# A change to a kernel

A Trainium2 kernel in raw Bass. Each change is traced through the code before it is run; then its result is given, and at the end why.

## The inputs

From the reference program:

~~~python
kernel_name = 'mk_adaln_d1_jaxref_r4_c7d84d'
~~~

The reference program's inputs, by name, type and shape:

~~~text
L0_attn_x: float32 [2, 2048, 256]
L0_attn_Wqkv: float32 [256, 256]
L0_attn_temp: float32 [16, 1]
L0_attn_Wout: float32 [256, 256]
L0_attn_bout: float32 [256]
L0_ffn_g1: float32 [256]
L0_ffn_g2: float32 [256]
L0_ffn_Wq: float32 [256, 256]
L0_ffn_Wkc: float32 [64, 256]
L0_ffn_Wvc: float32 [64, 256]
L0_ffn_Wo: float32 [256, 256]
L0_ffn_Wr: float32 [8, 256]
L0_ffn_expert_bias: float32 [8]
L0_ffn_sW1: float32 [256, 256]
L0_ffn_sW2: float32 [256, 256]
L0_ffn_sW3: float32 [256, 256]
L0_ffn_eW1: float32 [8, 256, 256]
L0_ffn_eW2: float32 [8, 256, 256]
L0_ffn_eW3: float32 [8, 256, 256]
L0_c: float32 [2, 256]
L0_wmod: float32 [256, 1536]
~~~

## The kernel

This version passes the check below. Parts that the changes do not touch are left out, as marked.

~~~python
from contextlib import ExitStack
import concourse.bass as bass
from concourse import mybir
ALU = mybir.AluOpType
ACT = mybir.ActivationFunctionType
F32 = mybir.dt.float32
F32R = mybir.dt.float32r
I32 = mybir.dt.int32
AX = mybir.AxisListType.X
P = 128
D = 256
NB = 2
NT = 16
S = 2048
NE = 8
# ... lines 16 to 70 left out
class Banks:
    def __init__(self):
        self.n, self.turn, self.count = 0, 0, {"a": 0, "v": 0}
        self.bank, self.pe, self.out, self.prev, self.held = {}, {}, {}, {}, {}
    def add(self, job, ring):
# ... lines 76 to 84 left out
def spread(todo, a, b):
    return [(a + (b - a) * i / len(todo), j) for i, j in enumerate(todo)]
def staged(n, names, *args):
    k = len(names)
    return [(name, *args, i - s) for i in range(n + k - 1) for s, name in enumerate(names) if 0 <= i - s < n]
def pairs(todo, n):
    return [tuple(todo[i:i + n]) for i in range(0, len(todo), n)]
def max_jobs(bh, qb):
    return ([("max_mm", bh, qb, i, c) for i in range(4) for c in range(4)]
# ... lines 94 to 101 stand in the diff
    return staged(NT, ("rl_scale", "rl_turn", "rl_mm"), b)
def route_jobs(b, n):
    return pairs([("choose", b)] * 20, n) + pairs([("count", b)] + [("place", b)] * 24, n)
def scatter_jobs(b):
    return [("scatter", b, i) for i in range(NT)]
def split_jobs(ex):
    return [("split_up", ex, 0), ("split_up", ex, 1), ("split_down", ex)]
def combine_jobs(b):
    return [tuple(([("gather", b * NT + i)] if i < NT else [])
                  + ([("finish", b * NT + i - NG + 1)] if i >= NG - 1 else [])) for i in range(NT + NG - 1)]
def flat(todo):
    return [x for j in todo for x in (j if isinstance(j[0], tuple) else [j])] if todo else []
def loop_order():
    slots = {(gs, part): [] for gs in range(NGS) for part in range(4)}
    maxima = []
# ... lines 117 to 129 stand in the diff
        if bh == 1:
            todo += spread(nx[:NT], 44, 92)
        if bh == 2:
            todo += spread(nx[NT:], 2, 50) + spread([("k_mm", 1, c) for c in range(4)], 54, 92)
# ... lines 134 to 140 stand in the diff
        if bh == 6:
            todo += [(30, ("load_w", NE)), (30, ("load_w", 0))] + spread(rl[18:42], 4, 92)
        if bh == 7:
            todo += spread(rl[42:], 4, 16) + spread(route_jobs(0, 2), 18, 60) + spread(scatter_jobs(0), 60, 92)
            todo += spread(split_jobs(NE), 4, 40)
        todo = sorted(todo, key=lambda x: x[0])
        for i in range(NSTEP):
            gs = bh * NSTEP + i
            for part in range(3):
                if part == 0 and gs + 1 < NGS and i == NSTEP - 1:
                    slots[gs, 3] += [j for _, j in todo]
                    todo = []
                while todo and todo[0][0] <= 3 * i + part:
                    slots[gs, part].append(todo.pop(0)[1])
    return {k: flat(v) for k, v in slots.items()}
TILES = ([(None, i) for i in range(NT)] + [(0, i) for i in range(NTI)] + [(1, i) for i in range(NTI)]
         + [(None, NT + i) for i in range(NT)])
# ... lines 158 to 168 stand in the diff
    for s in range(-2, NTL + 2):
        todo += [(n, list(made)) for at, n, made in side if at == s]
        order[s] = []
        for n, left in todo:
            for _ in range(min(int(n * (s + 1)) - int(n * s), len(left))):
                order[s].append(left.pop(0))
    order[NTL + 2] = [j for _, left in todo for j in left]
# ... lines 176 to 179 left out
    def wait_ge(self, sem, value):
        if self.had.get(sem.num, 0) < value:
            self.engine.wait_ge(sem, value)
            self.had[sem.num] = value
# ... lines 184 to 187 left out
def build(nc, I, out):
    with ExitStack() as ctx:
        _build(nc, ctx, I, out)
def _build(nc, ctx, I, out):
    named = {}
    def sem(name):
        if name not in named:
            named[name] = ctx.enter_context(nc.semaphore(name))
        return named[name]
    def sb(name, shape, dt=F32, c=None):
        return (c or ctx).enter_context(nc.sbuf_tensor(name, shape, dt))
# ... lines 199 to 210 stand in the diff
    tri = sb("tri", [P, 2, P])
    ebB = sb("ebB", [P, NE])
    pri = sb("pri", [P, NE])
    thr = sb("thr", [1, NTI])
    wr = sb("wr", [P, 2, NE])
    r_l = sb("r_l", [P, NT, NE])
    r_q = sb("r_q", [P, NT, NE])
    r_M = sb("r_M", [P, NE, NT])
    r_c = r_q[:, :, :].rearrange("p t e -> p (t e)").rearrange("p (e t) -> p e t", e=NE)
    r_e = sb("r_e", [P, 6, NE])
    r_i = sb("r_i", [P, NE], I32)
    with ExitStack() as c:
# ... lines 223 to 236 left out
    W = []
# ... lines 238 to 254 left out
    W.append(sb("w1", [P, 2, 2, S]))
    wT, w2T = [w[:, 0, :, :] for w in W], [w[:, 1, :, :] for w in W]
    c3 = ExitStack()
    VH = sb("VH", [P, NB * NT, 65], F32R, c=c3)
# ... lines 259 to 266 stand in the diff
    c1 = ExitStack()
    x = sb("x", [P, NB * NT, D], c=c1)
    rows = sb("rows", [P, NB, 3, D], c=c1)
    st = sb("st", [P, 4, 6], c=c1)
    mv = sb("mv", [P, NB * NT, 2], c=c1)
    sd = sb("sd", [P, NB * NT], c=c1)
    rs = sb("rs", [P, NB * NT], c=c1)
    nm = sb("nm", [P, NB * NT], c=c1)
    xn = sb("xn", [P, NXN, 4, D], c=c1)
    cT = sb("cT", [P, 2, NB], c=c1)
    sil = sb("sil", [P, 2, NB], c=c1)
# ... lines 278 to 283 stand in the diff
    wouts = sb("wouts", [P, 2, NB, D], c=c1)
    mask = sb("mask", [P, 2, 16], c=c1)
    tempB = sb("tempB", [P, 16], c=c1)
    LB = sb("LB", [P, 2, NB, 16], c=c1)
    ssq = sb("ssq", [P, 2, NB, 4], c=c1)
    n2 = sb("n2", [P, 2, NB], c=c1)
    piS = sb("piS", [P, 2, NB, 4], c=c1)
    dS = sb("dS", [P, 2, NB, 4], c=c1)
    cf = sb("cf", [P, 2, NB, 3], c=c1)
    lT = sb("lT", [16, 2, 512], c=c1)
    le = sb("le", [P, NB, NT, 16], c=c1)
    lm = sb("lm", [P, NB, NT, 3], c=c1)
    hT = X2[:, 0:8, :].rearrange("p a d -> p (a d)").rearrange("p (r c n) -> p r c n", r=2, c=2)
    silB = X2[:, 8:10, :].rearrange("p c (b n) -> p c b n", b=NB)
    gtmp = X2[:, 10:12, :]
    piE = X2[:, NT:NT + 8, :].rearrange("p (r t) d -> p r t d", r=2)
    piT = X2[:, NT + 8:2 * NT, :].rearrange("p a d -> p (a d)").rearrange("p (r c n) -> p r c n", r=2, c=2)
    junk = sb("junk", [P, 512], c=c1)
    wmod = W[1][:, :, :, :].rearrange("p a c n -> p (a c n)")[:, 0:12 * D].rearrange("p (c n) -> p c n", c=2)
    c1.close()
    QA2 = sb("QA2", [P, S], F32R, c=c3)
# ... lines 305 to 315 stand in the diff
    qaf = [q.bitcast(F32) for q in QA]
    vhf = VH[:, :, :].bitcast(F32)
    phf = PH[:, :, :].bitcast(F32)
    c3.close()
    wh = sb("wh", [P, NE, 2, 768], F32R)
    wl = sb("wl", [P, NE, 2, 768], F32R)
    xhf = xh[:, :, :, :].bitcast(F32)
    hhf = hh[:, :, :, :].bitcast(F32)
    xo = nxT[:, 1, 1024:2048].rearrange("p (s d) -> p s d", d=D)
    sx = xo[:, 0:NSX, :]
# ... lines 326 to 331 stand in the diff
    banks = Banks()
    for job in FRONT:
        banks.add(job, [0, 1, 2, 3, 4, 5, 6, 7])
    front = dict(banks.count, pe=banks.n)
    for gs in range(NGS):
        for part in (3, 0, 1, 2):
            for job in LOOP[gs, part]:
                banks.add(job, [5, 6, 7])
    loop = dict(banks.count, pe=banks.n)
    banks.turn = 0
    for s in range(-2, NTL + 3):
        for job in TAIL[s]:
            banks.add(job, [2, 7])
    def out_of(w, key):
        reader, value = banks.out[key]
        w.wait_ge(sem("act_out" if reader == "a" else "dve_out"), value)
    def pe_of(w, key):
        w.wait_ge(sem("pe_use"), banks.pe[key])
    def front_done(w):
        w.wait_ge(sem("pe_use"), front["pe"])
        w.wait_ge(sem("act_out"), front["a"])
        w.wait_ge(sem("dve_out"), front["v"])
        w.wait_ge(sem("h2"), 8)
        w.wait_ge(sem("x2"), 8)
        w.wait_ge(sem("ql"), 8)
        w.wait_ge(sem("qd"), 8)
        w.wait_ge(sem("kb"), 4)
        w.wait_ge(sem("xp"), 8)
# ... lines 360 to 368 stand in the diff
        w.wait_ge(sem("av"), 2 * NGS)
    def experts_free(w):
        w.wait_ge(sem("qk"), NGS)
    def q_free(w, bh):
        if bh < 2:
            pe_of(w, ("oproj", 1, 7, 0))
# ... lines 375 to 378 left out
    def k_free(w, b):
        if b == 0:
            pe_of(w, ("oproj", 0, 7, 0))
        else:
            front_done(w)
    def low_done(w, gs):
        w.wait_ge(sem("pl"), gs + 1)
# ... lines 386 to 395 left out
    def keys_free(w):
        w.wait_ge(sem("qk"), 4 * NSTEP)
        pe_of(w, ("max_mm", 3, 3, 3, 3, 0))
# ... lines 399 to 411 left out
    def xn_free(w, k):
        if 3 <= k < 11:
            pe_of(w, ("turn", k - 3, 1))
        elif k >= 11:
            w.wait_ge(sem("ssq2"), k - 10)
    block = ctx.enter_context(nc.Block())
    @block.sync
    def _(sp):
        w = Once(sp)
        def load_x(g):
# ... lines 422 to 440 stand in the diff
            k = order.index(ex) + 2
            if k < len(order):
                load_w(order[k])
        def fetch(s):
# ... lines 445 to 454 left out
            sp.dma_start(xg[:, q, :], xbuf[g][i * P:i * P + P, :]).then_inc(sem(f"d_xg{q}"), 16)
        def gather(n):
# ... lines 457 to 463 left out
            sp.dma_start(xo[:, s, :], tokens(x1d, b)[:, i, :]).then_inc(sem(f"d_xo{s}"), 16)
        def finish(n):
            b, i = n // NT, n % NT
            added(w, n)
            sp.dma_start(tokens(out, b)[:, i, :], X2[:, n, :]).then_inc(sem("d_out"), 16)
        sp.dma_start(ident[:, :], I["ident"]).then_inc(sem("d_ident"), 16)
        sp.dma_start(cT[:, :, :], I["cT"].rearrange("(c p) b -> p c b", p=P)).then_inc(sem("d_c"), 16)
        load_x(0)
        wms = I["wmod"].rearrange("(c p) n -> p c n", p=P)
        sp.dma_start(wmod[:, :, 0:512], wms[:, :, 0:512]).then_inc(sem("d_wm0"), 16)
        load_x(1)
        load_x(2)
        sp.dma_start(wmod[:, :, 512:1536], wms[:, :, 512:1536]).then_inc(sem("d_wm1"), 16)
# ... lines 477 to 482 left out
        sp.dma_start(woa[:, :, :], I["woA"]).then_inc(sem("d_woa"), 16)
        w.wait_ge(sem("zero"), 1)
        for b in range(NB):
            zv = xbuf[b].rearrange("(n p a) d -> n p a d", p=P, a=3)
            for n in range(NTI // 3):
                sp.dma_start(zv[n], bc(zero, 3, 1)).then_inc(sem("d_zero"), 16)
        for gs in range(NGS):
# ... lines 490 to 498 left out
    def _(act):
        w = Once(act)
        def silu():
            w.wait_ge(sem("d_c"), 16)
            act.activation(sc[:, :, :], cT[:, :, :], ACT.Exp, scale=-1.0).then_inc(sem("sil_e"), 1)
# ... lines 504 to 518 left out
        def project(g):
            b, cols = g // 4, slice(g % 4 * 512, g % 4 * 512 + 512)
# ... lines 521 to 529 left out
        def logits(b, g):
# ... lines 531 to 534 left out
            act.activation(lT[:, r, :], PS[0:16, k, :], ACT.Copy).then_inc(sem("act_out"), 1)
        def turn_logits(b, g):
            ts = slice(4 * g, 4 * g + 4)
            out_of(w, ("turn_logits", b, g, 0))
            act.activation(le[:, b, ts, :], le[:, b, ts, :], ACT.Exp).then_inc(sem("le"), 1)
        def spread_pi(b, g):
# ... lines 541 to 544 left out
            act.activation(piE[:, r, :, :].rearrange("p t (h d) -> p (t h) d", d=16),
                           bc(le[:, b, 4 * g:4 * g + 4, :].rearrange("p t h -> p (t h)"), 16, 2),
                           ACT.Copy).then_inc(sem("pi_e"), 1)
# ... lines 548 to 575 left out
        def nx_turn(b, i):
# ... lines 577 to 579 left out
            act.activation(nxT[:, :, i * P:i * P + P], PS[:, k, 0:256].rearrange("p (c n) -> p c n", c=2),
                           ACT.Copy).then_inc(sem("act_out"), 1)
        def k_mm(b, c):
            k, cols = banks.bank["k_mm", b, c, 0], slice(c * 512, c * 512 + 512)
            pe_of(w, ("k_mm", b, c, 0))
            k_free(w, b)
            act.activation(KA[b][:, cols], PS[:, k, :], ACT.Copy).then_inc(sem("ka"), 1)
        def v_mm(b, c):
# ... lines 588 to 590 left out
            act.activation(VH[:, n:n + 4, 0:64], PS[:, k, 0:256].rearrange("p (t d) -> p t d", d=64),
                           ACT.Copy).then_inc(sem("vh"), 1)
        def q_mm(b, pair, c):
            k, n = banks.bank["q_mm", b, pair, c, 0], 4 * (2 * b + pair) + c
            pe_of(w, ("q_mm", b, pair, c, 0))
            if n:
                w.wait_ge(sem("ql"), 2 * n)
            act.activation(qst[:, :], PS[:, k, :], ACT.Copy).then_inc(sem("act_out"), 1)
        def q_hi(b, pair, c):
            cols = slice(c * 512, c * 512 + 512)
            out_of(w, ("q_mm", b, pair, c, 0))
            for j in range(2):
                bh, r = 4 * b + 2 * pair + j, slice(64 * j, 64 * j + 64)
                q_free(w, bh)
                act.activation(QA[bh % 3][r, cols], qst[r, :], ACT.Copy).then_inc(sem("qh"), 1)
        def exp(gs):
            bk = 2 * (gs % 2)
# ... lines 608 to 633 stand in the diff
            act.activation(nx[:, 0, :], X2[:, n, :], ACT.Square, accum_out=ssq2[:, n:n + 1]).then_inc(sem("norm"), 1)
        def norm_root(b):
            ts = slice(b * NT, b * NT + NT)
            w.wait_ge(sem("norm"), NT * (b + 1))
            w.wait_ge(sem("nx"), NT * (b + 1))
            act.activation(rs2[:, ts], ssq2[:, ts], ACT.Sqrt, bias=eps[:, 1:2], scale=1.0 / D).then_inc(sem("norm_r"), 1)
        def rl_turn(b, i):
            k = banks.bank["rl_turn", b, i, 0]
            pe_of(w, ("rl_turn", b, i, 0))
# ... lines 643 to 647 left out
            act.activation(xT[:, i % 2, :, :], PS[:, k, 0:256].rearrange("p (c n) -> p c n", c=2),
                           ACT.Copy).then_inc(sem("act_out"), 1)
        def chooser(b):
            for step in range(20):
                if step == 2:
                    w.wait_ge(sem("r_sub"), b + 1)
                    act.activation(r_q[:, :, :], r_l[:, :, :], ACT.Exp).then_inc(sem("r_exp"), 1)
                if step == 17:
                    w.wait_ge(sem("r_gap"), b + 1)
                    act.activation(rm[:, 5, :], rm[:, 5, :], ACT.Exp).then_inc(sem("r_gexp"), 1)
# ... lines 658 to 669 left out
        def split_down(ex):
            k = order.index(ex)
            hi = wsh if ex == NE else wh[:, ex, :, :]
            act.activation(hi[:, :, 512:768], wst[:, k % 2, :, 512:768], ACT.Copy).then_inc(sem("w_hi"), 1)
        def fetch(s):
# ... lines 675 to 681 left out
            act.activation(xg[:, s % NXG, :], X2[:, i, :], ACT.Copy, scale=rs2[:, i:i + 1]).then_inc(sem("xg"), 1)
        def split_x(s):
# ... lines 684 to 687 left out
            act.activation(xh[:, s % 3, :, :], PS[:, 0, 0:256].rearrange("p (c n) -> p c n", c=2),
                           ACT.Copy).then_inc(sem("xh"), 1)
# ... lines 690 to 694 left out
        def split_h(s):
# ... lines 696 to 698 left out
            act.activation(hh[:, s % 3, :, :], PS[:, 1, 0:256].rearrange("p (c n) -> p c n", c=2),
                           ACT.Copy).then_inc(sem("hh"), 1)
        def down(s):
# ... lines 702 to 708 left out
            act.activation(yo[:, r, :], PS[:, 5 + s % 2, 0:256], ACT.Copy).then_inc(sem("yo"), 1)
# ... lines 710 to 713 left out
        act.dma_start(wr[:, :, :], I["wrT"].rearrange("(c p) n -> p c n", p=P)).then_inc(sem("d_wr"), 16)
        act.dma_start(ebB[:, :], I["ebias"].unsqueeze(0).to_broadcast([P, NE])).then_inc(sem("d_eb"), 16)
        act.dma_start(pri[:, :], I["pri"].unsqueeze(0).to_broadcast([P, NE])).then_inc(sem("d_pri"), 16)
# ... lines 717 to 720 left out
        act.dma_start(tempB[:, :], I["temp"].rearrange("h o -> o h").to_broadcast([P, 16])).then_inc(sem("d_tp"), 16)
        act.dma_start(wout[:, :, :], I["woutT"].rearrange("(c p) n -> p c n", p=P)).then_inc(sem("d_wo"), 16)
        act.dma_start(boutB[:, :], I["bout"].unsqueeze(0).to_broadcast([P, D])).then_inc(sem("d_bo"), 16)
# ... lines 724 to 733 left out
        for gs in range(NGS):
# ... lines 735 to 759 left out
    def _(dve):
        w = Once(dve)
        own = sem("dve_own")
        made = [0]
        def mark(ins):
            ins.then_inc(own, 1)
            made[0] += 1
        def silu():
# ... lines 768 to 772 left out
            dve.tensor_tensor(sil[:, :, :], sc[:, :, :], cT[:, :, :], ALU.mult).then_inc(sem("sil"), 1)
            w.wait_ge(sem("sil"), 1)
            dve.tensor_copy(silB[:, :, :, :], bc(sil[:, :, :], P, 3)).then_inc(sem("sil_b"), 1)
        def mod_cols():
# ... lines 777 to 780 left out
            dve.tensor_scalar_add(modc[:, 1, :, :], pm[:, 1, :, :], 1.0).then_inc(sem("dve_out"), 1)
# ... lines 782 to 786 left out
        def mod_rows(b, n):
            k = banks.bank["mod_rows", b, n, 0]
            pe_of(w, ("mod_rows", b, n, 0))
            if n == 0:
# ... lines 791 to 793 left out
                dve.tensor_copy(rows[:, b, 1, :], PS[:, k, D:512]).then_inc(sem("dve_out"), 1)
                w.wait_ge(sem("d_bo"), 16)
                w.wait_ge(own, made[0])
                dve.tensor_tensor(gab[:, b, :], rows[:, b, 0, :], boutB[:, :], ALU.mult).then_inc(sem("gab"), 1)
            else:
                dve.tensor_scalar_add(rows[:, b, 2, :], PS[:, k, 0:D], 1.0)
                away(PS[:, k, D:512]).then_inc(sem("dve_out"), 1)
                out_of(w, ("mod_rows", b, n, 0))
                dve.scalar_tensor_tensor(gb[:, b, :], gtmp[:, 0, :], -1.0, gtmp[:, 1, :], ALU.add,
                                         ALU.mult).then_inc(sem("rows"), 1)
# ... lines 804 to 828 left out
        def project(g):
            b, cols = g // 4, slice(g % 4 * 512, g % 4 * 512 + 512)
            for oc in range(2):
# ... lines 832 to 837 left out
                dve.tensor_copy(wT[b][:, oc, cols], PS[:, k, :]).then_inc(sem("wcopy" if oc else "dve_out"), 1)
# ... lines 839 to 861 left out
        def turn_logits(b, g):
            k, ts = banks.bank["turn_logits", b, g, 0], slice(4 * g, 4 * g + 4)
            pl = PS[:, k, 0:64].rearrange("p (t h) -> p t h", h=16)
# ... lines 865 to 867 left out
            dve.tensor_tensor(le[:, b, ts, :], pl, bc(lm[:, b, ts, 0], 16, 2), ALU.subtract).then_inc(sem("dve_out"), 1)
        def softmax(b, g):
# ... lines 870 to 875 left out
            dve.tensor_tensor(le[:, b, ts, :], le[:, b, ts, :], bc(lm[:, b, ts, 2], 16, 2),
                              ALU.mult).then_inc(sem("pi"), 1)
        def dots(b, g):
            r, cols = g % 2, slice(g * 512, g * 512 + 512)
# ... lines 880 to 886 left out
        def fold(b):
# ... lines 888 to 890 left out
            w.wait_ge(sem("rows"), 2)
# ... lines 892 to 910 left out
        def oproj(b, i):
# ... lines 912 to 914 left out
            dve.tensor_tensor(x[:, n:n + 2, :], PS[:, k, :].rearrange("p (t d) -> p t d", d=D), x[:, n:n + 2, :],
                              ALU.add).then_inc(sem("dve_out"), 1)
        def norm2(g):
# ... lines 918 to 921 left out
            dve.scalar_tensor_tensor(nm[:, ts], mv[:, ts, 0], -1.0, rs[:, ts], ALU.mult, ALU.mult).then_inc(sem("nm"), 1)
        def shift2(g):
            b, q = g // 4, (8 + g) % NXN
            w.wait_ge(sem("xn2"), g + 1)
            dve.tensor_tensor(xn[:, q, :, :], xn[:, q, :, :], bc(rows[:, b, 2, :], 4, 1), ALU.mult).then_inc(sem("sh2"), 1)
        def rsqrt2(g):
            ts = slice(4 * g, 4 * g + 4)
            w.wait_ge(sem("sq2"), g + 1)
            dve.reciprocal(rs2[:, ts], rs2[:, ts]).then_inc(sem("h2"), 1)
        def nx_scale(b, i):
# ... lines 932 to 934 left out
            dve.tensor_scalar(nx[:, n % NNX, :], X2[:, n, :], rs2[:, n:n + 1], None, ALU.mult).then_inc(sem("nx"), 1)
        def k_mm(b, c):
            k, cols = banks.bank["k_mm", b, c, 0], slice(c * 512, c * 512 + 512)
            w.wait_ge(sem("ka"), 4 * b + c + 1)
            dve.tensor_tensor(KA[b][64:128, cols], PS[64:128, k, :], KA[b][64:128, cols].bitcast(F32),
                              ALU.subtract).then_inc(sem("dve_out"), 1)
        def v_mm(b, c):
            k, n = banks.bank["v_mm", b, c, 0], b * NT + 4 * c
            w.wait_ge(sem("vh"), 4 * b + c + 1)
            dve.tensor_tensor(VL[:, n:n + 4, 0:64], PS[:, k, 0:256].rearrange("p (t d) -> p t d", d=64),
                              vhf[:, n:n + 4, 0:64], ALU.subtract).then_inc(sem("dve_out"), 1)
        def q_lo(b, pair, c):
            cols, n = slice(c * 512, c * 512 + 512), 4 * (2 * b + pair) + c
            for j in range(2):
                bh, r = 4 * b + 2 * pair + j, slice(64 * j, 64 * j + 64)
                w.wait_ge(sem("qh"), 2 * n + j + 1)
                q_free(w, bh)
                dve.tensor_tensor(QB[bh % 3][0:64, cols], qst[r, :], qaf[bh % 3][r, cols],
                                  ALU.subtract).then_inc(sem("ql"), 1)
        def max_mm(bh, qb, i, c):
            k = banks.bank["max_mm", bh, qb, i, c, 0]
            pe_of(w, ("max_mm", bh, qb, i, c, 0))
            dve.tensor_reduce(mx[:, qb % 2, i, c:c + 1], PS[:, k, :], AX, ALU.max).then_inc(sem("dve_out"), 1)
        def max_row(bh, qb):
# ... lines 959 to 986 stand in the diff
            dve.reciprocal(rs2[:, ts], rs2[:, ts]).then_inc(sem("rs"), 1)
        def rl_scale(b, i):
            n = b * NT + i
            w.wait_ge(sem("rs"), b + 1)
            nx_free(w, NB * NT + n)
            dve.tensor_scalar(nx[:, (NB * NT + n) % NNX, :], X2[:, n, :], rs2[:, n:n + 1], None,
                              ALU.mult).then_inc(sem("nx"), 1)
        def rl_mm(b, i):
            k = banks.bank["rl_mm", b, i, 0]
            pe_of(w, ("rl_mm", b, i, 0))
# ... lines 997 to 999 left out
            dve.tensor_tensor(r_l[:, i, :], PS[:, k, 0:NE], ebB[:, :], ALU.add).then_inc(sem("dve_out"), 1)
        def b8(ap):
            return bc(ap, NE, 2)
        def chooser(b):
# ... lines 1004 to 1007 left out
            dve.tensor_tensor(r_l[:, :, :], r_l[:, :, :], b8(rm[:, 0, :]), ALU.subtract).then_inc(sem("r_sub"), 1)
# ... lines 1009 to 1040 left out
            dve.tensor_tensor(r_M[:, :, :], oh1[:, :, :].rearrange("p t e -> p e t"),
                              oh2[:, :, :].rearrange("p t e -> p e t"), ALU.add).then_inc(sem("r_M"), 1)
            dve.tensor_tensor(rm[:, 5, :], rm[:, 3, :], rm[:, 2, :], ALU.subtract).then_inc(sem("r_gap"), 1)
# ... lines 1044 to 1051 left out
            dve.tensor_tensor(gate[:, b, 1, :], rm[:, 5, :], gate[:, b, 0, :], ALU.mult).then_inc(sem("gate"), 1)
            yield
        def count(b):
            k = banks.bank["count", b, 0]
            pe_of(w, ("count", b, 0))
            dve.tensor_copy(r_pt[:, :, :, :].rearrange("p a e t -> p (a e t)"), PS[:, k, 0:256]).then_inc(sem("dve_out"), 1)
        def placer(b):
# ... lines 1059 to 1116 left out
            dve.tensor_scalar(texp[:, b, :], r_v[:, :], float(NE - 1), None, ALU.min).then_inc(sem("texp"), 1)
# ... lines 1118 to 1123 left out
        def scatter(b, i):
# ... lines 1125 to 1129 left out
            dve.tensor_scalar(sx[:, r, :], X2[:, n, :], rs2[:, n:n + 1], None, ALU.mult).then_inc(sem("sx"), 1)
        def split_up(ex, dc):
# ... lines 1132 to 1135 left out
            dve.scalar_tensor_tensor(lo[:, dc, 0:512], wst[:, k % 2, dc, 0:512], g2c[:, dc:dc + 1],
                                     hi[:, dc, 0:512].bitcast(F32), ALU.mult, ALU.subtract).then_inc(sem("w_lo"), 1)
        def split_down(ex):
# ... lines 1139 to 1141 left out
            dve.tensor_tensor(lo[:, :, 512:768], wst[:, k % 2, :, 512:768], hi[:, :, 512:768].bitcast(F32),
                              ALU.subtract).then_inc(sem("w_lo"), 1)
        def split_x(s):
# ... lines 1145 to 1148 left out
            dve.tensor_tensor(xl[:, s % 3, :, :], PS[:, 0, 0:256].rearrange("p (c n) -> p c n", c=2), xhf[:, s % 3, :, :],
                              ALU.subtract).then_inc(sem("xl"), 1)
        def up(s):
# ... lines 1152 to 1154 left out
            dve.tensor_tensor(hg[:, s % 2, :], PS[:, 3 + s % 2, 256:512], sg[:, s % 2, :], ALU.mult).then_inc(sem("hg"), 1)
        def split_h(s):
# ... lines 1157 to 1159 left out
            dve.tensor_tensor(hl[:, s % 3, :, :], PS[:, 1, 0:256].rearrange("p (c n) -> p c n", c=2), hhf[:, s % 3, :, :],
                              ALU.subtract).then_inc(sem("hl"), 1)
        def down(s):
# ... lines 1163 to 1168 left out
            dve.tensor_tensor(X2[:, i, :], PS[:, 5 + s % 2, 0:256], X2[:, i, :], ALU.add).then_inc(sem("ys"), 1)
        def finish(n):
            b, i, s = n // NT, n % NT, n % NG
            w.wait_ge(sem(f"d_pair{s}"), 32 * (n // NG + 1))
            w.wait_ge(sem("gate"), b + 1)
            w.wait_ge(sem("ys"), shared_done(n))
            mark(dve.scalar_tensor_tensor(X2[:, n, :], y12[:, s, 0, :], gate[:, b, 0, i:i + 1], X2[:, n, :], ALU.mult, ALU.add))
            w.wait_ge(own, made[0])
# ... lines 1177 to 1183 stand in the diff
                dve.tensor_tensor(X2[:, n, :], X2[:, n, :], xo[:, s, :], ALU.add).then_inc(sem("add_v"), 1)
        dve.memset(eps[:, 0:1], EPS_LN)
        dve.memset(eps[:, 1:2], EPS_RMS).then_inc(sem("eps"), 1)
        w.wait_ge(sem("d_wr"), 16)
        w.wait_ge(sem("d_g2"), 16)
        for dc in range(2):
            ins = dve.tensor_scalar(wr[:, dc, :], wr[:, dc, :], g2c[:, dc:dc + 1], None, ALU.mult)
        ins.then_inc(sem("wr"), 1)
        work = {"silu": silu, "mod_cols": mod_cols, "mod_rows": mod_rows, "stats": stats, "norm1": norm1,
# ... lines 1193 to 1199 stand in the diff
        for gs in range(NGS):
            run(work, LOOP[gs, 3])
            run(work, LOOP[gs, 0])
            low(gs)
# ... lines 1204 to 1217 left out
    def _(pool):
        w = Once(pool)
        had = []
        def after_last(name):
            if had:
                w.wait_ge(sem(had[-1]), had.count(had[-1]))
            had.append(name)
        def add_bias(g):
# ... lines 1226 to 1229 left out
            pool.tensor_tensor(x[:, 4 * g:4 * g + 4, :], x[:, 4 * g:4 * g + 4, :], bc(gab[:, b, :], 4, 1),
                               ALU.add).then_inc(sem("xp"), 1)
        def dots(b, g):
            r, cols = g % 2, slice(g * 512, g * 512 + 512)
            for oc in range(2):
# ... lines 1235 to 1238 left out
                pool.tensor_tensor(wT[b][:, oc, cols], wT[b][:, oc, cols], piT[:, r, oc, :],
                                   ALU.mult).then_inc(sem("dotg"), 1)
        def shift2(g):
            b, q, ts = g // 4, (8 + g) % NXN, slice(4 * g, 4 * g + 4)
            w.wait_ge(sem("sh2"), g + 1)
            w.wait_ge(sem("rows"), 2)
# ... lines 1245 to 1250 left out
            pool.tensor_tensor(X2[:, ts, :], xn[:, q, :, :], bc(rows[:, b, 1, :], 4, 1), ALU.add).then_inc(sem("x2"), 1)
# ... lines 1252 to 1255 left out
        def k_mm(b, c):
            cols = slice(c * 512, c * 512 + 512)
            w.wait_ge(sem("ka"), 4 * b + c + 1)
            k_free(w, b)
            after_last("kb")
            pool.tensor_copy(KB[b][0:64, cols], KA[b][0:64, cols]).then_inc(sem("kb"), 1)
        def q_hi(b, pair, c):
            cols, n = slice(c * 512, c * 512 + 512), 4 * (2 * b + pair) + c
            for j in range(2):
                bh, r, o = 4 * b + 2 * pair + j, slice(64 * j, 64 * j + 64), slice(64 - 64 * j, 128 - 64 * j)
                w.wait_ge(sem("qh"), 2 * n + j + 1)
# ... lines 1267 to 1272 stand in the diff
            w.wait_ge(sem("slot"), 2 * b + 2)
            w.wait_ge(sem("d_zero"), 16 * 26)
            for j in range(2):
                pool.indirect_dma_start(
                    out=xbuf[b], out_offset=bass.IndirectOffsetOnAxis(ap=slot[:, b, j, i:i + 1], axis=0),
                    in_=sx[:, r, :], in_offset=None).then_inc(sem(f"d_sx{r}"), 16)
        def gather(n):
# ... lines 1280 to 1289 left out
        def finish(n):
            if added_by_pool(n):
                s = n % NG
                w.wait_ge(sem("gated"), n + 1)
                w.wait_ge(sem(f"d_xo{s}"), 16 * (n // NG + 1))
                after_last("add_g")
                pool.tensor_tensor(X2[:, n, :], X2[:, n, :], xo[:, s, :], ALU.add).then_inc(sem("add_g"), 1)
        after_last("zero")
        pool.memset(zero, 0.0).then_inc(sem("zero"), 1)
        after_last("ones")
        pool.memset(VH[:, :, 64:65].bitcast(F32), 1.0).then_inc(sem("ones"), 1)
# ... lines 1301 to 1307 stand in the diff
            for part in range(3):
                if part == 0:
                    run(work, LOOP[gs, 3])
                run(work, LOOP[gs, part])
        for s in range(-2, NTL + 3):
            run(work, TAIL[s])
    @block.tensor
    def _(pe):
        w = Once(pe)
        regs = {}
        def bank(*key):
            if banks.prev[key]:
                reader, value = banks.prev[key]
                w.wait_ge(sem("act_out" if reader == "a" else "dve_out"), value)
            return banks.bank[key]
# ... lines 1323 to 1422 left out
        def max_mm(bh, qb, i, c):
            b = bh // 4
            q_dup(bh, qb)
            out_of(w, ("k_mm", b, c, 0))
            k = bank("max_mm", bh, qb, i, c, 0)
            q0 = (4 * qb + i) * P
            pe.matmul(PS[:, k, :], QA[bh % 3][:, q0:q0 + P], KA[b][:, c * 512:c * 512 + 512], start=True,
                      stop=True).then_inc(sem("pe_use"), 1)
        def max_turn(bh, qb):
# ... lines 1432 to 1450 stand in the diff
            w.wait_ge(sem("kb"), 4 * b + kp // 2 + 1)
            w.wait_ge(sem("neg"), b + 1)
            if gs >= 2:
                w.wait_ge(sem("pt"), gs - 1)
            for n in range(2):
                k0 = (2 * kp + n) * P
                pe.matmul(PS[:, bk + n, :], KA[b][:, k0:k0 + P], QA[qs][:, qcols], start=True, stop=False)
            for n in range(2):
                k0 = (2 * kp + n) * P
                mm = pe.matmul(PS[:, bk + n, :], KB[b][0:65, k0:k0 + P], QB[qs][0:65, qcols], start=False, stop=True)
            mm.then_inc(sem("qk"), 1)
        def av(gs, n):
# ... lines 1463 to 1469 stand in the diff
            out_of(w, ("v_mm", b, kp // 2, 0))
            if first and gs:
# ... lines 1472 to 1478 stand in the diff
            k = bank("rl_turn", b, i, 0)
            for dc in range(2):
                mm = pe.transpose(PS[:, k, dc * P:dc * P + P], nx[:, n % NNX, dc * P:dc * P + P], ident[:, :])
            mm.then_inc(sem("pe_use"), 1)
        def rl_mm(b, i):
            w.wait_ge(sem("wr"), 1)
            out_of(w, ("rl_turn", b, i, 0))
            k = bank("rl_mm", b, i, 0)
            for dc in range(2):
                mm = pe.matmul(PS[:, k, 0:NE], xT[:, i % 2, dc, :], wr[:, dc, :], start=(dc == 0), stop=(dc == 1))
# ... lines 1489 to 1511 left out
        def up(s):
            ex, k, r, n = regs.get(s), 3 + s % 2, s % 3, 0
            w.wait_ge(sem("xl"), s + 1)
            w.wait_ge(sem("w_lo"), 3 if TILES[s][0] is None else 3 * (NE + 1))
# ... lines 1516 to 1533 left out
        def down(s):
            ex, k, r, n = regs.get(s), 5 + s % 2, s % 3, 0
# ... lines 1536 to 1554 left out
        for gs in range(NGS):
# ... lines 1556 to 1562 left out
        for gs in range(NGS - 2, NGS):
# ... lines 1564 to 1568 left out
        w.wait_ge(sem("dve_out"), loop["v"])
# ... lines 1570 to 1580 left out
def kernel(**inputs):
    import numpy as np
    import concourse.bacc as bacc
    from concourse.bass_utils import run_bass_kernel_spmd
    a = {k: np.asarray(v) for k, v in inputs.items()}
    def tr(w):
# ... lines 1587 to 1595 stand in the diff
        wexp[NE, :, i * D:i * D + D] = tr(a["L0_ffn_" + s])
    wk = tr(a["L0_ffn_Wkc"])
    arrays = {
        "x": a["L0_attn_x"], "cT": tr(a["L0_c"]), "wmod": a["L0_wmod"],
# ... lines 1600 to 1606 stand in the diff
        "pri": np.arange(NE, 0, -1).astype(np.float32),
    }
    nc = bacc.Bacc("TRN2", target_bir_lowering=False, num_devices=1)
    I, feeds = {}, {}
    for n, v in arrays.items():
        v = np.ascontiguousarray(v)
        feeds["in_" + n] = v
        I[n] = nc.dram_tensor("in_" + n, v.shape, mybir.dt.from_np(v.dtype), kind="ExternalInput").ap()
    out = nc.dram_tensor("out_0", (NB, S, D), F32, kind="ExternalOutput").ap()
# ... lines 1616 to 1618 left out
~~~

## The check

Each version is built for the chip and then run in the instruction-level simulator with its race detector on. The run must end, and the outputs must be finite and agree with the reference within bounds. A version can fail by a data race, a semaphore race, a deadlock, NaN or inf, wrong values, a read of memory that it has not written, or a refusal by the build. The simulator fills memory that was never written with NaN and refuses most reads of bytes that still belong to an earlier tile.

## Change 1, to the kernel above

~~~diff
--- before.py
+++ after.py
@@ -94,8 +94,8 @@
             + [("max_row", bh, qb), ("rest",), ("rest",), ("max_turn", bh, qb)])
 def q_jobs(b, pair):
     return [(n, b, pair, c) for c in range(4) for n in ("q_mm", "q_hi", "q_lo")]
-def proj_jobs(bh, qb):
-    return [("proj", bh, 4 * qb + i) for i in range(4)]
+def proj_jobs(pair, qb):
+    return [("proj", pair, 4 * qb + i) for i in range(4)]
 def norm_jobs(b):
     return [("norm", b, i) for i in range(NT)] + [("norm_root", b)]
 def rlog_jobs(b):
@@ -117,13 +117,18 @@
     for n in range(1, 32):
         maxima += spread(max_jobs(n // 4, n % 4), 24 * (n - 1) - 8, 24 * (n - 1) + 15)
     maxima = [x for x in maxima if x[1] not in FRONT]
+    projections = []
+    for pair in range(4):
+        for qb in range(4 if pair < 3 else 2):
+            at = 192 * pair + 96 + 24 * qb + 48
+            projections += spread(proj_jobs(pair, qb), at, at + 78 if pair < 3 else at + 23)
     for bh in range(8):
         todo = [(max(at - 96 * bh, 0), j) for at, j in maxima if at < 96 * bh + 96]
         maxima = maxima[len(todo):]
-        for qb in range(3):
-            todo += spread(proj_jobs(bh, qb), 24 * qb + 31, min(24 * qb + 54, 95))
-        if bh > 0:
-            todo += spread(proj_jobs(bh - 1, 3), 7, 30)
+        for block in range(4 * bh - 1, 4 * bh + 3):
+            at = 24 * (block - 4 * bh) + 27
+            todo += [(at + 6 * i, (name, *divmod(block, 4))) for i, name in enumerate(("z_out", "z_inv", "z_back")) if block >= 0]
+        todo += [(at - 96 * bh, j) for at, j in projections if 96 * bh <= at < 96 * bh + 96]
         if bh in (1, 3, 5):
             todo += spread(q_jobs((bh + 1) // 4, (bh + 1) // 2 % 2), 0, 40)
         nx = staged(NT, ("nx_scale", "nx_turn"), 1)
@@ -134,7 +139,7 @@
         if bh == 3:
             todo += spread([("v_mm", 1, c) for c in range(4)], 20, 80)
         if bh == 4:
-            todo += spread(norm_jobs(0), 62, 92)
+            todo += spread(norm_jobs(0), 78, 95)
         rl = rlog_jobs(0)
         if bh == 5:
             todo += spread(rl[:18], 30, 92)
@@ -158,11 +163,13 @@
 NTL = len(TILES)
 def tail_order():
     norm = norm_jobs(1)
-    last = [x for j, p in enumerate(proj_jobs(7, 3)) for x in (norm[j], p)] + norm[4:]
-    side = [(-2, 9, last),
-            (2, 2, [j for ex in range(NE) for j in split_jobs(ex)]),
-            (2, 2.5, rlog_jobs(1)),
-            (22, 1, route_jobs(1, 5) + scatter_jobs(1)),
+    last = [[x for j, p in enumerate(proj_jobs(3, qb)) for x in (norm[4 * qb - 8 + j], p)] for qb in (2, 3)]
+    side = [(-2, 9, [("z_out", 7, 3)] + last[0]),
+            (0, 1, [("z_inv", 7, 3), ("z_back", 7, 3)]),
+            (3, 9, last[1] + norm[8:]),
+            (4, 2.5, [j for ex in range(NE) for j in split_jobs(ex)]),
+            (5, 2.5, rlog_jobs(1)),
+            (25, 1, route_jobs(1, 5) + scatter_jobs(1)),
             (NT + NTI + 3, 0.5, combine_jobs(0)),
             (NT + 2 * NTI + 1, 1, combine_jobs(1))]
     order, todo = {}, []
@@ -199,12 +206,13 @@
     PS = ctx.enter_context(nc.psum_tensor("PS", [P, 8, 512], F32))
     ident = sb("ident", [P, P])
     X2 = sb("X2", [P, NB * NT, D])
-    gb = sb("gb", [P, NB, D])
     g1c = sb("g1c", [P, 2])
     g2c = sb("g2c", [P, 2])
     eps = sb("eps", [P, 2])
     ssq2 = sb("ssq2", [P, NB * NT])
     rs2 = sb("rs2", [P, NB * NT])
+    gbd = nc.dram_tensor("gb_scratch", [P, NB, D], F32, kind="Internal").ap()
+    zd = [nc.dram_tensor(f"z_scratch{i}", [1, 512], F32, kind="Internal").ap() for i in range(2)]
     x1d = nc.dram_tensor("x1_scratch", [NB, S, D], F32, kind="Internal").ap()
     xbuf = [nc.dram_tensor(f"xbuf{b}", [NTI * P, D], F32, kind="Internal").ap() for b in range(NB)]
     ybuf = [nc.dram_tensor(f"ybuf{b}", [NTI * P, D], F32, kind="Internal").ap() for b in range(NB)]
@@ -259,8 +267,7 @@
     VL = sb("VL", [P, NB * NT, 65], F32R, c=c3)
     mx = sb("mx", [P, 2, 4, 4], c=c3)
     m16 = sb("m16", [P, 2, 4], c=c3)
-    mT = sb("mT", [4, 2, P], F32R, c=c3)
-    rz = sb("rz", [P, 2, 1], c=c3)
+    mT = sb("mT", [4, P], F32R, c=c3)
     wk = sb("wk", [P, 2, P], c=c3)
     wv = sb("wv", [P, 2, 64], c=c3)
     wqp = sb("wqp", [P, 2, D], c=c3)
@@ -278,6 +285,7 @@
     sc = sb("sc", [P, 2, NB], c=c1)
     modc = sb("modc", [P, 2, 2, NB], c=c1)
     gab = sb("gab", [P, NB, D], c=c1)
+    gb = sb("gb", [P, NB, D], c=c1)
     boutB = sb("boutB", [P, D], c=c1)
     wqkv = sb("wqkv", [P, 2, D], c=c1)
     wout = sb("wout", [P, 2, D], c=c1)
@@ -305,11 +313,15 @@
     QB2 = sb("QB2", [P, S], F32R, c=c3)
     KA1 = sb("KA1", [P, S], F32R, c=c3)
     KB1 = sb("KB1", [P, S], F32R, c=c3)
-    PT = sb("PT", [P, 2, 1024], c=c3)
+    with ExitStack() as c:
+        PT = sb("PT", [P, 4, 1024], c=c)
+    PL = sb("PL", [P, 4, 1024], F32R, c=c3)
     PH = sb("PH", [P, 4, 1024], F32R, c=c3)
-    PL = sb("PL", [P, 3, 1024], F32R, c=c3)
-    O = sb("O", [65, 1024], c=c3)
-    woa = sb("woa", [65, 4, 257], c=c3)
+    OZ = sb("OZ", [65, 512], c=c3)
+    Z = sb("Z", [64, 512], c=c3)
+    z4 = sb("z4", [P, 4], c=c3)
+    O = sb("O", [P, S], c=c3)
+    woa = sb("woa", [P, 2, 256], c=c3)
     QA = [Q01[0][:, :], Q01[1][:, :], QA2[:, :]]
     QB = [Q01[2][:, :], Q01[3][:, :], QB2[:, :]]
     KA, KB = [KA0[:, :], KA1[:, :]], [KB0[:, :], KB1[:, :]]
@@ -326,6 +338,7 @@
     wst = nxT[:, :, :].rearrange("p c n -> p (c n)")[:, 0:4 * 768].rearrange("p (s c n) -> p s c n", s=2, c=2)
     wsh = KA0[:, 0:2 * 768].rearrange("p (c n) -> p c n", c=2)
     wsl = KB0[:, 0:2 * 768].rearrange("p (c n) -> p c n", c=2)
+    gbt = W[0][:, 1, 0, 2 * 768:2 * 768 + NB * D].rearrange("p (b d) -> p b d", b=NB)
     def tokens(ap, b):
         return ap[b].rearrange("(p t) d -> p t d", t=NT)
     LOOP, TAIL = loop_order(), tail_order()
@@ -360,9 +373,11 @@
         w.wait_ge(sem("dotg"), 16)
         w.wait_ge(sem("d_spill0"), 16)
         w.wait_ge(sem("d_spill1"), 16)
+        w.wait_ge(sem("d_gbs"), 16)
     def attention_done(w):
-        pe_of(w, ("proj", 7, NT - 1, 0))
-        out_of(w, ("proj", 7, NT - 1, 0))
+        pe_of(w, ("proj", 3, NT - 1, 0))
+        out_of(w, ("proj", 3, NT - 1, 0))
+        w.wait_ge(sem("on"), 32)
         w.wait_ge(sem("pt_h"), NGS)
         w.wait_ge(sem("o"), 32)
         w.wait_ge(sem("pl"), NGS)
@@ -422,19 +437,26 @@
             b, i = divmod(g, 4)
             sp.dma_start(x[:, 4 * g:4 * g + 4, :], tokens(I["x"], b)[:, 4 * i:4 * i + 4, :]).then_inc(sem(f"d_x{g}"), 16)
         def spill(b):
+            if b == 0:
+                w.wait_ge(sem("rows"), 2)
+                sp.dma_start(gbd, gb[:, :, :]).then_inc(sem("d_gbs"), 16)
             out_of(w, ("oproj", b, 7, 0))
             sp.dma_start(tokens(x1d, b), x[:, b * NT:b * NT + NT, :]).then_inc(sem(f"d_spill{b}"), 16)
         def max_turn(bh, qb):
-            s, qs = qb % 2, bh % 3
+            qs = bh % 3
             out_of(w, ("max_turn", bh, qb, 0))
             q_free(w, bh)
             sp.dma_start(QB[qs][64:65, qb * 512:qb * 512 + 512].bitcast(F32),
-                         mT[:, s, :].bitcast(F32)).then_inc(sem(f"d_m{s}"), 16)
+                         mT[:, :].bitcast(F32)).then_inc(sem("d_m"), 16)
         def load_w(ex):
             k = order.index(ex)
             pe_of(w, ("q_mm", 1, 1, 3, 0))
             if k >= 2:
                 w.wait_ge(sem("w_lo"), 3 * (k - 1))
+            if ex == NE:
+                keys_free(w)
+                w.wait_ge(sem("d_gbs"), 16)
+                sp.dma_start(gbt, gbd).then_inc(sem("d_gbl"), 16)
             sp.dma_start(wst[:, k % 2, :, :], I["wexp"].rearrange("e (c p) n -> e p c n", p=P)[ex]).then_inc(
                 sem(f"d_w{k % 2}"), 16)
         def split_down(ex):
@@ -608,26 +630,23 @@
             w.wait_ge(sem("qk"), gs + 1)
             if gs == 0:
                 front_done(w)
-            if gs >= 2:
-                low_done(w, gs - 2)
-            act.activation(PT[:, gs % 2, :], PS[:, bk:bk + 2, :].rearrange("p a n -> p (a n)"), ACT.Exp,
+            if gs >= 4:
+                w.wait_ge(sem("av"), 2 * (gs - 3))
+            act.activation(PT[:, gs % 4, :], PS[:, bk:bk + 2, :].rearrange("p a n -> p (a n)"), ACT.Exp,
                            scale=0.125).then_inc(sem("pt"), 1)
             w.wait_ge(sem("pt"), gs + 1)
-            if gs >= 4:
-                w.wait_ge(sem("av"), 2 * (gs - 3))
-            act.activation(PH[:, gs % 4, :], PT[:, gs % 2, :], ACT.Copy).then_inc(sem("pt_h"), 1)
+            act.activation(PH[:, gs % 4, :], PT[:, gs % 4, :], ACT.Copy).then_inc(sem("pt_h"), 1)
         def o_out(gs):
             block, kp = divmod(gs, 8)
             if kp < 7:
                 return
-            r = block % 2
             w.wait_ge(sem("av"), 2 * gs + 2)
-            if block >= 2:
-                pe_of(w, ("proj", (block - 2) // 4, 4 * ((block - 2) % 4) + 3, 0))
-            act.activation(O[:, r * 512:r * 512 + 512], PS[0:65, 4, :], ACT.Copy).then_inc(sem("o"), 1)
+            if block:
+                w.wait_ge(sem("on"), block)
+            act.activation(OZ[:, :], PS[0:65, 4, :], ACT.Copy).then_inc(sem("o"), 1)
         def norm(b, i):
             n = b * NT + i
-            out_of(w, ("proj", 4 * b + 3, i, 0))
+            out_of(w, ("proj", 2 * b + 1, i, 0))
             pe_of(w, ("rl_turn", 0, NT - 1, 0) if b else ("nx_turn", 1, NT - 1, 0))
             if n:
                 w.wait_ge(sem("norm"), n)
@@ -959,28 +978,26 @@
             out_of(w, ("max_mm", bh, qb, 3, 3, 0))
             dve.tensor_reduce(m16[:, qb % 2, :], mx[:, qb % 2, :, :], AX, ALU.max).then_inc(sem("m16"), 1)
         def max_turn(bh, qb):
-            k, earlier = banks.bank["max_turn", bh, qb, 0], 2 * bh + qb // 2
+            k, earlier = banks.bank["max_turn", bh, qb, 0], 4 * bh + qb
             pe_of(w, ("max_turn", bh, qb, 0))
             if earlier:
-                w.wait_ge(sem(f"d_m{qb % 2}"), 16 * earlier)
-            dve.tensor_copy(mT[:, qb % 2, :], PS[0:4, k, 0:P]).then_inc(sem("dve_out"), 1)
-        def proj(bh, i):
-            b, s, k = bh // 4, i % 2, banks.bank["proj", bh, i, 0]
+                w.wait_ge(sem("d_m"), 16 * earlier)
+            dve.tensor_copy(mT[:, :], PS[0:4, k, 0:P]).then_inc(sem("dve_out"), 1)
+        def z_inv(bh, qb):
+            w.wait_ge(sem("d_z4"), 16 * (4 * bh + qb + 1))
+            dve.reciprocal(z4[:, :], z4[:, :]).then_inc(sem("z_inv"), 1)
+        def proj(pair, i):
+            b, k = pair // 2, banks.bank["proj", pair, i, 0]
             n = b * NT + i
-            pe_of(w, ("proj", bh, i, 0))
-            mark(dve.reciprocal(rz[:, s, :], PS[:, k, 256:257]))
-            w.wait_ge(own, made[0])
-            if bh % 4:
-                out_of(w, ("proj", bh - 1, i, 0))
-            dve.scalar_tensor_tensor(X2[:, n, :], PS[:, k, 0:256], rz[:, s, :], X2[:, n, :], ALU.mult,
-                                     ALU.add).then_inc(sem("dve_out"), 1)
+            pe_of(w, ("proj", pair, i, 0))
+            if pair % 2:
+                out_of(w, ("proj", pair - 1, i, 0))
+            dve.tensor_tensor(X2[:, n, :], PS[:, k, 0:256], X2[:, n, :], ALU.add).then_inc(sem("dve_out"), 1)
         def low(gs):
             w.wait_ge(sem("pt_h"), gs + 1)
             if gs == 0:
                 front_done(w)
-            if gs >= 3:
-                w.wait_ge(sem("av"), 2 * (gs - 2))
-            dve.tensor_tensor(PL[:, gs % 3, :], PT[:, gs % 2, :], phf[:, gs % 4, :], ALU.subtract).then_inc(sem("pl"), 1)
+            dve.tensor_tensor(PL[:, gs % 4, :], PT[:, gs % 4, :], phf[:, gs % 4, :], ALU.subtract).then_inc(sem("pl"), 1)
         def norm_root(b):
             ts = slice(b * NT, b * NT + NT)
             w.wait_ge(sem("norm_r"), b + 1)
@@ -1177,7 +1194,8 @@
             dve.scalar_tensor_tensor(X2[:, n, :], y12[:, s, 1, :], gate[:, b, 1, i:i + 1], X2[:, n, :], ALU.mult,
                                      ALU.add).then_inc(sem("comb"), 1)
             w.wait_ge(sem("comb"), n + 1)
-            dve.tensor_tensor(X2[:, n, :], X2[:, n, :], gb[:, b, :], ALU.mult).then_inc(sem("gated"), 1)
+            w.wait_ge(sem("d_gbl"), 16)
+            dve.tensor_tensor(X2[:, n, :], X2[:, n, :], gbt[:, b, :], ALU.mult).then_inc(sem("gated"), 1)
             if not added_by_pool(n):
                 w.wait_ge(sem("gated"), n + 1)
                 w.wait_ge(sem(f"d_xo{s}"), 16 * (n // NG + 1))
@@ -1193,7 +1211,7 @@
                 "project": project, "fold_g1": fold_g1, "scales": scales, "turn_logits": turn_logits,
                 "softmax": softmax, "dots": dots, "fold": fold, "oproj": oproj, "norm2": norm2, "shift2": shift2,
                 "rsqrt2": rsqrt2, "nx_scale": nx_scale, "k_mm": k_mm, "v_mm": v_mm, "q_lo": q_lo, "max_mm": max_mm,
-                "max_row": max_row, "max_turn": max_turn, "proj": proj, "norm_root": norm_root,
+                "max_row": max_row, "max_turn": max_turn, "z_inv": z_inv, "proj": proj, "norm_root": norm_root,
                 "rl_scale": rl_scale, "rl_mm": rl_mm, "choose": choose, "count": count, "place": place,
                 "scatter": scatter, "split_up": split_up, "split_down": split_down, "finish": finish}
         run(work, FRONT)
@@ -1267,6 +1285,27 @@
                 q_free(w, bh)
                 after_last("qd")
                 pool.tensor_copy(QA[bh % 3][o, cols], QA[bh % 3][r, cols]).then_inc(sem("qd"), 1)
+        def z_out(bh, qb):
+            block = 4 * bh + qb
+            w.wait_ge(sem("o"), block + 1)
+            if block:
+                w.wait_ge(sem("d_zb"), 16 * block)
+            pool.dma_start(zd[0], OZ[64:65, :]).then_inc(sem("d_za"), 16)
+            w.wait_ge(sem("d_za"), 16 * (block + 1))
+            pool.dma_start(z4[:, :], zd[0].rearrange("o (p n) -> (o p) n", n=4)).then_inc(sem("d_z4"), 16)
+        def z_back(bh, qb):
+            block, v, cols = 4 * bh + qb, slice(bh % 2 * 64, bh % 2 * 64 + 64), slice(qb * 512, qb * 512 + 512)
+            w.wait_ge(sem("z_inv"), block + 1)
+            pool.dma_start(zd[1].rearrange("o (p n) -> (o p) n", n=4), z4[:, :]).then_inc(sem("d_zb"), 16)
+            w.wait_ge(sem("d_zb"), 16 * (block + 1))
+            if block:
+                w.wait_ge(sem("on"), block)
+            pool.dma_start(Z[:, :], zd[1].to_broadcast([64, 512])).then_inc(sem("d_z"), 16)
+            w.wait_ge(sem("d_z"), 16 * (block + 1))
+            if bh % 2 == 0 and bh:
+                pe_of(w, ("proj", bh // 2 - 1, 4 * qb + 3, 0))
+            after_last("on")
+            pool.tensor_tensor(O[v, cols], OZ[0:64, :], Z[:, :], ALU.mult).then_inc(sem("on"), 1)
         def scatter(b, i):
             n, r = b * NT + i, (b * NT + i) % NSX
             w.wait_ge(sem("sx"), n + 1)
@@ -1301,7 +1340,7 @@
         after_last("ones")
         pool.memset(VL[:, :, 64:65].bitcast(F32), 0.0).then_inc(sem("ones"), 1)
         work = {"add_bias": add_bias, "dots": dots, "shift2": shift2, "minus_one": minus_one, "k_mm": k_mm,
-                "q_hi": q_hi, "scatter": scatter, "gather": gather, "finish": finish}
+                "q_hi": q_hi, "z_out": z_out, "z_back": z_back, "scatter": scatter, "gather": gather, "finish": finish}
         run(work, FRONT)
         minus_one(1)
         for gs in range(NGS):
@@ -1432,19 +1471,18 @@
             w.wait_ge(sem("m16"), 4 * bh + qb + 1)
             k = bank("max_turn", bh, qb, 0)
             pe.transpose(PS[0:4, k, 0:P], m16[:, qb % 2, :], ident[:, :]).then_inc(sem("pe_use"), 1)
-        def proj(bh, i):
-            qb, n = i // 4, i % 8
+        def proj(pair, i):
             w.wait_ge(sem("d_woa"), 16)
-            w.wait_ge(sem("o"), 4 * bh + qb + 1)
-            k = bank("proj", bh, i, 0)
-            pe.matmul(PS[:, k, 0:257], O[0:65, n * P:n * P + P], woa[0:65, bh % 4, :], start=True,
+            w.wait_ge(sem("on"), 8 * pair + 4 + i // 4 + 1)
+            k = bank("proj", pair, i, 0)
+            pe.matmul(PS[:, k, 0:256], O[:, i * P:i * P + P], woa[:, pair % 2, :], start=True,
                       stop=True).then_inc(sem("pe_use"), 1)
         def qk(gs):
             bh, i = divmod(gs, NSTEP)
             b, qs = bh // 4, bh % 3
             qb, kp = divmod(i, 8)
             bk, qcols = 2 * (gs % 2), slice(qb * 512, qb * 512 + 512)
-            w.wait_ge(sem(f"d_m{qb % 2}"), 16 * (2 * bh + qb // 2 + 1))
+            w.wait_ge(sem("d_m"), 16 * (4 * bh + qb + 1))
             q_dup(bh, qb)
             w.wait_ge(sem("ql"), 8 * (bh // 2) + 2 * qb + bh % 2 + 1)
             out_of(w, ("k_mm", b, kp // 2, 0))
@@ -1463,7 +1501,7 @@
             bh, i = divmod(gs, NSTEP)
             b = bh // 4
             qb, kp = divmod(i, 8)
-            h, r, t, c = gs % 4, gs % 3, b * NT + 2 * kp + n, slice(n * 512, n * 512 + 512)
+            h, t, c = gs % 4, b * NT + 2 * kp + n, slice(n * 512, n * 512 + 512)
             first, last = (kp, n) == (0, 0), (kp, n) == (7, 1)
             w.wait_ge(sem("pt_h"), gs + 1)
             low_done(w, gs)
@@ -1472,7 +1510,7 @@
                 w.wait_ge(sem("o"), gs // 8)
             pe.matmul(PS[0:65, 4, :], VH[:, t, :], PH[:, h, c], start=first, stop=False)
             pe.matmul(PS[0:65, 4, :], VL[:, t, :], PH[:, h, c], start=False, stop=False)
-            pe.matmul(PS[0:65, 4, :], VH[:, t, :], PL[:, r, c], start=False, stop=last).then_inc(sem("av"), 1)
+            pe.matmul(PS[0:65, 4, :], VH[:, t, :], PL[:, h, c], start=False, stop=last).then_inc(sem("av"), 1)
         def rl_turn(b, i):
             n = NB * NT + b * NT + i
             w.wait_ge(sem("nx"), n + 1)
@@ -1587,9 +1625,6 @@
         return np.ascontiguousarray(np.swapaxes(w, -1, -2))
     mask = np.zeros((D, 16), np.float32)
     mask[np.arange(D), np.arange(D) // 16] = 1.0
-    woa = np.zeros((65, 4, 257), np.float32)
-    woa[0:64, :, 0:256] = tr(a["L0_ffn_Wo"]).reshape(4, 64, D).transpose(1, 0, 2)
-    woa[64, :, 256] = 1.0
     wexp = np.zeros((NE + 1, D, 768), np.float32)
     for i, (e, s) in enumerate((("eW1", "sW1"), ("eW3", "sW3"), ("eW2", "sW2"))):
         wexp[:NE, :, i * D:i * D + D] = tr(a["L0_ffn_" + e])
@@ -1600,7 +1635,7 @@
         "wqkvT": tr(a["L0_attn_Wqkv"]), "woutT": tr(a["L0_attn_Wout"]), "bout": a["L0_attn_bout"],
         "temp": a["L0_attn_temp"], "g1": tr(a["L0_ffn_g1"].reshape(2, P)), "g2": tr(a["L0_ffn_g2"].reshape(2, P)),
         "wqT": tr(a["L0_ffn_Wq"]), "wkcT2": np.concatenate([wk, wk], axis=1), "wvcT": tr(a["L0_ffn_Wvc"]),
-        "woA": woa, "wrT": tr(a["L0_ffn_Wr"]), "ebias": a["L0_ffn_expert_bias"], "wexp": wexp,
+        "woA": tr(a["L0_ffn_Wo"]).reshape(2, P, D).transpose(1, 0, 2), "wrT": tr(a["L0_ffn_Wr"]), "ebias": a["L0_ffn_expert_bias"], "wexp": wexp,
         "ident": np.eye(P, dtype=np.float32),
         "tri": np.stack([np.triu(np.ones((P, P), np.float32), 1), np.ones((P, P), np.float32)], axis=1),
         "thr": (np.arange(NTI) * P).astype(np.float32).reshape(1, NTI), "mask": mask,
~~~

### Trace

1. Hunks in order.
 - `proj_jobs` goes per pair of heads. `loop_order` gains `projections` and `z_out`/`z_inv`/`z_back`; `norm_jobs(0)` moves to 78..95.
 - `tail_order` is re-timed.
 - `gb` moves into `c1`; DRAM `gbd` and `zd` are new.
 - `mT` becomes [4,P]; `rz` goes.
 - `PT` [P,4,1024] closes at once, so `PL` takes its bytes. `OZ`, `Z`, `z4`, a [P,S] `O` and a [P,2,256] `woa` follow.
 - `gbt` is a view in `W[0]`.
 - `front_done` adds `d_gbs`; `attention_done` adds `on`.
 - SP: `spill`, `max_turn` (one `d_m`), `load_w`.
 - ACT: `exp`, `o_out`, `norm`.
 - DVE: `max_turn`, `z_inv`, `proj`, `low`, `finish`, the work table.
 - Pool: `z_out`, `z_back`. PE: `proj`, `qk`, `av`. Host: `woA`.

2. Space. Later `c3` part, old: 8192+16384+12288+4096+4112 = 45072, plus `rz` 8 and `mT` 1024. New: 16384+16384+2048+2048+16+8192+2048 = 47120, plus `mT` 512. Growth is 1528 bytes, and `gb` leaves the permanent part with 2048. The `c1` peak also shrinks, by 520. Space closes.

3. PT and PL share bytes. `exp(gs)` writes slot gs%4 after `w.wait_ge(sem("av"), 2 * (gs - 3))`. At gs=4 that is av ≥ 2, so both matmul groups of gs=0 have read PL and PH slot 0. At gs=255 it is 504 = av(251) complete. ACT waits on `pt` before the Copy into PH. `low` waits `pt_h` ≥ gs+1, then subtracts in place at identical indices, so each element is read before its own write. `av` passes `low_done`, then reads `PL[:, h, c]`. The removed DVE wait on `av` is inherited through `pt_h`. Can it stall? exp(gs) needs av(gs-4), which needs low(gs-4); nothing there needs exp(gs). Closed.

4. One `mT` buffer. DVE's copy for (bh,qb) waits d_m ≥ 16*(4bh+qb), so only one DMA is ever in flight on `d_m`, and qk's 16*(4bh+qb+1) means that row landed. The DMA page's warning about two DMAs sharing one semaphore does not apply. Block 0 skips the wait; block 31 waits 496.

5. The z chain for block k. ACT `o_out` waits av, then `on` ≥ k, so OZ's rows were multiplied. Row 64 was read under `d_za`, which Pool awaited before that multiply. `z_out` waits o ≥ k+1 and d_zb ≥ 16k, so z4's previous store finished. zd[0]'s earlier reader finished before the reciprocal, which Pool awaited through `z_inv`. Pool then waits d_za before the z4 load, and DVE waits d_z4 ≥ 16(k+1). `z_back` stores, waits d_zb, requires on ≥ k before overwriting Z, and waits d_z. zd[1]'s prior read was awaited by d_z. Every DMA dependence has a full-count wait, which is what the Trainium skill's DMA page demands. Shapes: [1,512] to [128,4] and back, then broadcast to [64,512].

6. O. Even bh > 0 waits `pe_of(("proj", bh // 2 - 1, 4 * qb + 3, 0))`, the last reader of those columns if the four tiles are issued in order, as spread gives. Odd bh follows on Pool in order. PE waits on ≥ 8*pair+4+i//4+1: for pair 0, i=0 that is 5, block 4 = (1,0), the second half. For pair 3, i=15 it is 32. Weights: `reshape(2, P, D)` rows 0..63 are the even head, matching `v`. GpSimd touches only SBUF.

7. Does that wait close a cycle? z_back(2pair+2, qb) sits at 192pair+24qb+231; the last proj of the group at 192pair+24qb+144+58.5 = 202.5 on the same base, earlier. The proj starts at +144, its z_back at +135. z_out(k) at 24k+27 follows z_back(k-1) at 24k+15. Block 30's z_back is at 87 in bh 7. Blocks -1 are filtered and block 31 is in the tail. z_inv at 24k+33 is index 8k+11, two steps after z_out's index 8k+9. The exact av and o_out placement lines are left out; the drain loop over the last two gs fits a lag of two, for which no cycle appears.

8. norm(0,i) at 462+i needs proj(1,i): tile 15 at 466.5 against 477, tile 11 at 442.5. Good. X2 accumulation waits on the earlier pair when `pair % 2`.

9. Tail. s=-2 at rate 9 takes z_out plus eight jobs. proj(3,8..11) wait on ≥ 31, produced in the loop. z_inv at s=0, z_back at s=1, proj(3,12..15) at s=3, all norms and norm_root by s=4 (17 jobs of 18). Expert splits run from s=4 to 13, before tile 16. Router logits start at 5: 48 jobs end by s=24, routing at 25. Nine route entries and sixteen scatters end at s=49, before tile 55.

10. A lost wait? The old tail proj itself asked for o ≥ 32 before the tiles; the new one asks only for on ≥ 31 at s=-2. `up(1)` writes bank 4, which o_out(255) reads. `up` waits `xl` ≥ 2; DVE's split_x reads `xhf`, which ACT's `split_x` writes. ACT is strict FIFO, so if o_out(255) precedes ACT's tail, as z_out at s=-2 suggests, the read is ordered. The exact ACT lines are left out.

11. gb. `spill(0)` waits rows ≥ 2 (one increment per b), stores, and `front_done` awaits `d_gbs` before `exp(0)` reuses `c1` bytes. `load_w(NE)` waits `keys_free` and `d_gbs`, then loads columns 1536..2047. `wsh` uses KA0 0..1535. The placement of KA0 in W[0] is left out; `keys_free` and `k_free` fit it. `finish` waits `d_gbl`.

12. Expert weights overlay O, OZ, Z and PL; `attention_done` adds on ≥ 32, which implies every z DMA finished, and proj(3,15) covers woa and O.

13. No fault found. The riskiest access is PL over PT, closed by `w.wait_ge(sem("av"), 2 * (gs - 3))`; next is bank 4 in step 10, closed by `w.wait_ge(sem("xl"), s + 1)`. The forecast is a pass, with residual doubt over unseen loop order.

Verdict before the run: it passes the check (chance of passing: 80 in 100).

### Result

The version passed the check. It also gave the right result on a Trainium2 chip.

## Why change 1 passed

A near version deadlocked:

~~~text
DeadlockException: Deadlock detected!
simulate(): machine quiescent with 25 timeline(s) still parked — deadlock:
  Core 0: ACT waits for PE, PE waits for DVE, DVE waits for ACT.
  Core 0: ACT is stuck at I-2450 (EventSemaphore, just before kernel.py:687): pe_use (Sem117) is 788 and must be >= 790. PE I-14807 (Matmult, kernel.py:1478) would add 1, but PE is stuck at it; 34 more instructions would add to it.
  Core 0: PE is stuck at I-14807 (Matmult, kernel.py:1478): dve_out (Sem114) is 674 and must be >= 675. DVE I-6617 (TensorTensor, kernel.py:995) would add 1, but comes 14 instructions aft
~~~

From that version to this one:

~~~diff
--- before.py
+++ after.py
@@ -168,5 +168,5 @@
             (0, 1, [("z_inv", 7, 3), ("z_back", 7, 3)]),
             (3, 9, last[1] + norm[8:]),
-            (2, 2, [j for ex in range(NE) for j in split_jobs(ex)]),
+            (4, 2.5, [j for ex in range(NE) for j in split_jobs(ex)]),
             (5, 2.5, rlog_jobs(1)),
             (25, 1, route_jobs(1, 5) + scatter_jobs(1)),
~~~

The fragile place is the tail order. Expert weights reuse attention's bytes. `attention_done` waits on `pe_of(w, ("proj", 3, NT - 1, 0))`, so no split that needs it may precede the last projections on DVE, which frees their banks; a split on ACT matters because the DVE half waits for it. The line that keeps this is `(4, 2.5, [j for ex in range(NE) for j in split_jobs(ex)])`. `(3, 9, last[1] + norm[8:])` issues nine jobs at s=3, among them all four of proj(3,12..15); the splits start at s=4, behind the norms.

The near version differs only in `(2, 2, ...)`, which puts splits at s=2, ahead of those four. Its message fits. ACT needs pe_use 790 and sees 788: proj 12 and 13 have run, 14 and 15 have not (likely, as the message prints no job names). PE is stuck at a Matmult that needs dve_out 675, likely proj 14, since the tail ring `[2, 7]` has two banks and proj 14 takes proj 12's. The TensorTensor that would free it comes after DVE's stuck point. DVE waits for ACT, likely a split awaiting the high half. ACT's waits before the split are left out.

The rule comes from the code and the message: each engine runs its jobs in listed order, so a wait may not depend on a job listed later on an engine that it blocks.

The trace in hindsight. The forecast was right, but the decisive risk was only half reached. Step 9 decides it: proj(3,12..15) at s=3, splits from s=4 to 13; recounted, both hold. It never asked what an earlier split would do. Step 12 met `attention_done` as a matter of data only, and step 13 named PL over PT as riskiest. Steps 7, 10 and 11 rested in part on left-out lines; the pass settles the doubts about av placement, bank 4 and KA0's place for the simulator, and the chip run gave a right result.

To carry over. When work is re-timed across in-order engine queues, list for each wait on a late job (here `attention_done` on the last projection) every engine it blocks, and check that nothing the late job needs, a bank release included, is queued behind it there.
